# Four selective-scan image layers: convolution, four-direction scan, normalisation, gating and projection

A Trainium2 kernel in raw Bass, and a series of changes to it. Each change is traced through the code, then its result is given.

Each layer runs a loop over batch elements on every engine, and each element's scan is 16 chunks of 1024 positions, four directions by four column spans, each cut into 24 units of eight channels by 16 states. PE spreads the step sizes and inputs of a unit into PSUM, ACT turns the step sizes into decays, DVE scans, ACT keeps the carry, Pool multiplies by C and PE sums the result. While one chunk is scanned, ACT, DVE and Pool compute the next chunk's softplus in fixed slots named by `ACT_STEPS`, `REST_AT` and `POOL_STEPS`, through shared tiles such as `wz`, `az`, `rz` and `lz`. SP loads chunks and stores results from `yoA`, `yoB` and the two `xout` tiles. Order across engines comes from hand-written semaphores, most of them wrapped in `Signal`, whose `at` turns an element and a count into a wait value, with an optional start credit of 32 that lets a count be negative.

## The inputs

The reference program's inputs, by name, type and shape:

~~~text
x: float32 [8, 64, 64, 96]
L0_conv_in_proj_w: float32 [384, 96]
L0_conv_conv_w: float32 [192, 1, 3, 3]
L0_conv_conv_b: float32 [192]
L0_conv_x_proj_w: float32 [152, 192]
L0_conv_dt_projs_w: float32 [768, 6]
L0_conv_A_logs: float32 [768, 16]
L0_conv_Ds: float32 [768]
L0_conv_dt_projs_bias: float32 [768]
L0_conv_norm_w: float32 [192]
L0_conv_norm_b: float32 [192]
L0_conv_out_proj_w: float32 [96, 192]
L1_conv_in_proj_w: float32 [384, 96]
L1_conv_conv_w: float32 [192, 1, 3, 3]
L1_conv_conv_b: float32 [192]
L1_conv_x_proj_weight: float32 [4, 38, 192]
L1_conv_dt_projs_weight: float32 [4, 192, 6]
L1_conv_dt_projs_bias: float32 [4, 192]
L1_conv_A_logs: float32 [768, 16]
L1_conv_Ds: float32 [768]
L1_conv_direction_Bs: float32 [4, 16]
L1_conv_pf_w1: float32 [32, 2]
L1_conv_pf_b1: float32 [32]
L1_conv_pf_w2: float32 [4, 32]
L1_conv_pf_b2: float32 [4]
L1_conv_ln_g: float32 [192]
L1_conv_ln_b: float32 [192]
L1_conv_out_proj_w: float32 [96, 192]
L2_conv_in_proj_w: float32 [384, 96]
L2_conv_conv_w: float32 [192, 1, 3, 3]
L2_conv_conv_b: float32 [192]
L2_conv_x_proj_weight: float32 [4, 38, 192]
L2_conv_dt_projs_weight: float32 [4, 192, 6]
L2_conv_dt_projs_bias: float32 [4, 192]
L2_conv_A_logs: float32 [768, 16]
L2_conv_Ds: float32 [768]
L2_conv_ln_gamma: float32 [192]
L2_conv_ln_beta: float32 [192]
L2_conv_out_proj_w: float32 [96, 192]
L3_conv_in_proj_w: float32 [384, 96]
L3_conv_conv_w: float32 [192, 1, 3, 3]
L3_conv_conv_b: float32 [192]
L3_conv_x_proj_weight: float32 [4, 38, 192]
L3_conv_dt_projs_weight: float32 [4, 192, 6]
L3_conv_dt_projs_bias: float32 [4, 192]
L3_conv_A_logs: float32 [768, 16]
L3_conv_Ds: float32 [768]
L3_conv_ln_gamma: float32 [192]
L3_conv_ln_beta: float32 [192]
L3_conv_out_proj_w: float32 [96, 192]
~~~

## The kernel

This version passes the check below. Parts that the changes do not touch are left out, as marked.

~~~python
from contextlib import ExitStack
import numpy as np
import concourse.bass as bass
from concourse import mybir
ALU = mybir.AluOpType
ACT = mybir.ActivationFunctionType
AX_X = mybir.AxisListType.X
F32 = mybir.dt.float32
F32R = mybir.dt.float32r
U32 = mybir.dt.uint32
P = 128
HH = WW = 64
L = HH * WW
DM = 96
DI = 192
DB = DI - P
K = 4
N = 16
R = 6
XD = R + 2 * N
G8 = P // N
UN = DI // G8
UA = P // G8
CH = 1024
NC = L // CH
SL = 512
NS = L // SL
BLK = L // P
RDA = 4
RH = 8
LEAD = 5
Z_AT = (6, 16)
ACT_STEPS = {6: [("soft", 0, 0)], 8: [("split", 2), ("soft", 0, 1)], 9: [("soft", 0, 2)], 10: [("soft", 0, 3)],
             11: [("soft", 0, 4)], 16: [("soft", 1, 0)], 17: [("soft", 1, 1)], 18: [("soft", 1, 2), ("split", 0)],
             19: [("soft", 1, 3)], 20: [("split", 1)], 21: [("soft", 1, 4)]}
REST_AT, DU_B_AT, OUT_A_AT = (10, 21), 6, 22
POOL_STEPS = {7: [("split", 2)], 10: [("soft", 0, 0)], 12: [("soft", 0, 1)], 14: [("soft", 0, 2)], 15: [("split", 0)],
              18: [("split", 1)], 22: [("soft", 1, 0)], 25: [("soft", 1, 1)]}
CREDIT = 32
PADW = WW + 2
LAYERS = [
    dict(name="L0_conv", xproj="x_proj_w", dtw="dt_projs_w", g="norm_w", b="norm_b", eps=1e-6, dirs=["n", "w", "rn", "rw"]),
    dict(name="L1_conv", xproj="x_proj_weight", dtw="dt_projs_weight", g="ln_g", b="ln_b", eps=1e-5, dirs=["g"] * 4),
    dict(name="L2_conv", xproj="x_proj_weight", dtw="dt_projs_weight", g="ln_gamma", b="ln_beta", eps=1e-5, dirs=["n", "w", "rn", "rw"]),
    dict(name="L3_conv", xproj="x_proj_weight", dtw="dt_projs_weight", g="ln_gamma", b="ln_beta", eps=1e-5, dirs=["n", "rn", "w", "rw"]),
]
def unit_place(t):
    if t < UA:
        return True, t % 4, t // 4
    return False, (t - UA) % 2, (t - UA) // 2
def by_columns(ap):
    return ap.rearrange("p (h w) -> p w h", w=WW)
def span(i, n):
    return slice(i * n, (i + 1) * n) if isinstance(i, int) else bass.ds(i * n, n)
def by_order(spec):
    d = spec["dirs"]
    return list(range(K)) if d[0] == "g" else [d.index(kind) for kind in ("n", "rn", "w", "rw")]
def build(nc, B, layers, t_in, out):
    ctx = ExitStack()
    with ctx:
        def sb(name, shape, dt=F32):
            return ctx.enter_context(nc.sbuf_tensor(name, shape, dt))
        def sem(name):
            return ctx.enter_context(nc.semaphore(name))
        def dram(name, shape):
            return nc.dram_tensor(name, shape, F32, kind="Internal").ap()
# ... lines 67 to 83 left out
        V_D, V_DTB, V_CB, V_G, V_B, V_DS = 0, 4, 8, 9, 10, 13
# ... lines 85 to 98 left out
        SHARED = 36 * CH
        with nc.sbuf_tensor("split_parts", [P, 12 * CH], F32R) as parts:
# ... lines 101 to 103 left out
        def place(n, start=None):
            if start is not None:
                at[0] = start
            a = arena[:, at[0]:at[0] + n]
            at[0] += n
            return a
# ... lines 110 to 153 left out
        ps = ctx.enter_context(nc.psum_tensor("banks", [P, 8, 512], F32))
        def bank(i, rows=P, cols=512, row0=0):
            return ps[row0:row0 + rows, i, 0:cols]
# ... lines 157 to 160 left out
            def __init__(self, c, m, k):
                self.c, self.m, self.k = (c, m, k) if not isinstance(c, int) else (None, 0, c * m + k)
            def __add__(self, n):
                return Count(self.c, self.m, self.k + n) if self.c is not None else Count(0, 0, self.k + n)
            def __sub__(self, n):
                return self + -n
            def __mul__(self, n):
                return Count(self.c, self.m * n, self.k * n) if self.c is not None else Count(0, 0, self.k * n)
        class Signal:
            def __init__(self, name, per, credit=CREDIT):
                self.h, self.per, self.credit = sem(name), per, credit
            def at(self, gb, n):
                b, g0 = gb
                n = n if isinstance(n, Count) else Count(0, 0, n)
                v = g0 * self.per + n.k + self.credit
                assert v >= 0
                if n.c is not None:
                    v = n.c * n.m + v
                return b * self.per + v
        CHK = K * NC
        CONV_ENDS = [4 * (i // 3) + (1, 2, 4)[i % 3] for i in range(3 * NS // 2)]
# ... lines 182 to 206 left out
        ld_all = [Signal(f"chunk_loaded{i}", CHK // 2 * 64, 0) for i in range(2)]
        ld_mix = [Signal(f"chunk_loaded_mixed{i}", CHK // 2 * (2 + 2 * K) * 16, 0) for i in range(2)]
        ld_r = Signal("rank_loaded", CHK * 16, 0)
        dt_f = Signal("dt_spread", CHK * UN)
        du_f = Signal("du_spread", CHK * UN)
        ex = Signal("decay_ready", CHK * UN)
        dbu = Signal("dbu_ready", CHK * UN)
        sc = Signal("scanned", CHK * UN)
        ca = Signal("carry_kept", CHK * UN)
        pr = Signal("times_c", CHK * UN)
        yq = Signal("y_summed", CHK * 6)
        ev = Signal("y_out", CHK * 2)
        stA = Signal("yA_stored", CHK * 16)
        stB = Signal("yB_stored", CHK * 16)
        z_pe = Signal("z_ready", CHK * 2)
        z_act = Signal("z_taken", CHK * 2)
        sp_a = Signal("softplus_abs", CHK * 2)
        sp_e = Signal("softplus_exp", CHK * 2)
        sp_w = Signal("softplus_one_plus", CHK * 2)
        sp_l = Signal("softplus_log", CHK * 2)
        sp_r = Signal("softplus_rest", CHK * 2)
        sp_s = Signal("softplus_partial", CHK * 2)
        dt_ok = Signal("dt_ready", CHK * 2)
        du_ok = Signal("du_ready", CHK * 2)
        hi_ok = Signal("hi_ready", CHK * 3)
        lo_ok = Signal("lo_ready", CHK * 3)
# ... lines 233 to 236 left out
        zz_act = Signal("gate_ready", 2 * NS)
        mu_pe = Signal("mean_ready", NS)
        yc = Signal("y_centred", NS)
        sq_act = Signal("squares_ready", NS)
        va_pe = Signal("variance_ready", NS)
        ln_act = Signal("log_variance", NS)
        rs_act = Signal("rstd_ready", NS)
        yn = Signal("y_normed", NS)
        af = Signal("y_affine", NS)
        gt = Signal("y_gated", NS)
        op_pe = Signal("out_projected", NS)
        xo = Signal("x_out", NS)
        xo_st = [Signal(f"x_stored{i}", NS // 2 * 16) for i in range(2)]
        tk_pe = Signal("tokens_turned", BLK // 2)
        tk_cp = Signal("tokens_copied", BLK // 2)
        tk_st = Signal("tokens_stored", 4 * 16, 0)
        tg = [Signal(f"tokens_gathered{i}", K // 2 * BLK * 16, 0) for i in range(2)]
        pm_cpA = Signal("gatheredA_copied", K * NS)
        pm_cpB = Signal("gatheredB_copied", K * NS)
        ga_pe = Signal("gatheredA_turned", K * NS)
        gb_pe = Signal("gatheredB_turned", K * NS)
        yt_ld = [Signal(f"scan_y_loaded{i}", 2 * 32, 0) for i in range(2)]
        yt_pe = Signal("y_tokens_turned", K * BLK // 2)
        yt_act = Signal("y_tokens_weighted", K * BLK // 2)
        ys_st = [Signal(f"y_tokens_stored{k}", BLK * 16, 0) for k in range(K)]
# ... lines 262 to 270 left out
        def reverse(kind):
            return "r" in kind
        def stored(kind):
            return int("w" in kind)
        def place_of(c, kind):
            return c * -1 + (NC - 1) if reverse(kind) else c
        def x_tiles(tab, k):
            return (xs_one, xs_two)[k % 2 if tab else 0]
        def ln_eps(li, rows=P):
            return vecA[0:rows, 11:12] if layers[li]["eps"] == 1e-6 else vecA[0:rows, 12:13]
        def per_layer():
            for i, spec in enumerate(layers):
                yield i, spec, i * B, spec["dirs"][0] == "g"
        def loaded(eng, li, b, c, k):
            s, one = (ld_mix, (2 + 2 * K) * 16) if mixed[li] else (ld_all, 64)
            alike = sum(q == mixed[li] for q in mixed[:li])
            eng.wait_ge(s[k % 2].h, s[k % 2].at((b, alike * B), Count(c, 2 * one, (k // 2 + 1) * one)))
        def nxt(c, k):
            return (c, k + 1) if k < K - 1 else (c + 1, 0)
        def chunks(eng, body):
            with eng.Fori(0, NC - 1) as c:
                for k in range(K):
                    body(c, k, False)
            for k in range(K):
                body(NC - 1, k, k == K - 1)
        def uno(c, k, t):
            return Count(c, K * UN, k * UN + t)
        def cno(c, k):
            return Count(c, K, k)
        def passed(eng):
            eng.sem_inc(step_done[eng], 1)
        def credit(eng, *signals):
            for s in signals:
                eng.sem_inc(s.h, CREDIT)
        @block.sync
        def _(sp):
            credit(sp, *xo_st, stA, stB)
            sp.wait_ge(init_dve, 1)
            for dst, src in ((ident[:], t_in["c_ident"]), (spread, t_in["c_spread"]), (gather8[:], t_in["c_gather8"]),
                             (mean192[:], t_in["c_mean192"]), (mean3[:], t_in["c_mean3"]), (order[:], t_in["c_order"])):
                sp.dma_start(dst, src).then_inc(const_in, 16)
            for li, spec, g0, tab in per_layer():
                src_x = t_in["x"] if li == 0 else stream[li - 1]
                dst_x = out if li == len(layers) - 1 else stream[li]
                nm = spec["name"] + "_"
                if li:
                    for i in range(2):
                        sp.wait_ge(xo_st[i].h, xo_st[i].at((0, g0), 0))
                loads = [(w_in[:], t_in[nm + "in_proj_w"]),
                         (cw_rows[0:DM, :], t_in[nm + "conv_w"].unsqueeze(0).broadcast_to([DM, 9 * DI])),
# ... lines 321 to 338 left out
                def x_of(b):
                    sp.dma_start(x_in[0:DM, :], src_x[b]).then_inc(x_ld.h, 16)
                def element(b, last_one):
                    gb, tb, nb = (b, g0), (b, 0), (b, g0 - B * sum(is_tab[:li]))
                    ld = ld_mix if mixed[li] else ld_all
                    def load(c, k):
                        par = k % 2
                        sp.wait_ge(z_pe.h, z_pe.at(gb, cno(c, k) * 2))
                        passed(sp)
                        kind = spec["dirs"][k]
                        cols = span(place_of(c, kind), CH)
                        sp.dma_start(rank[0:R, :], xd_d[k, 0:R, cols]).then_inc(ld_r.h, 16)
                        sp.wait_ge(ev.h, ev.at(gb, (cno(c, k) - 1) * 2))
                        passed(sp)
                        sp.wait_ge(pr.h, pr.at(gb, (cno(c, k) - 1) * UN))
                        passed(sp)
                        sp.wait_ge(du_ok.h, du_ok.at(gb, cno(c, k) * 2))
                        passed(sp)
                        src, (xA, xB) = k if tab else stored(kind), x_tiles(tab, k)
# ... lines 358 to 368 left out
                    if tab:
                        for q in range(4):
                            blocks = slice(q * BLK // 4, (q + 1) * BLK // 4)
                            sp.wait_ge(tk_cp.h, tk_cp.at(tb, (q + 1) * BLK // 8))
                            sp.dma_start(xtok_d.rearrange("(n p) d -> p n d", p=P)[:, blocks, :],
                                         tok_x.rearrange("p (n d) -> p n d", d=DI)[:, blocks, :]).then_inc(tk_st.h, 16)
                        for k in range(K):
                            sp.wait_ge(pm_dve.h, pm_dve.at(gb, k + 1))
                            sp.wait_ge(pm_act.h, pm_act.at(gb, k + 1))
                            sp.dma_start(xs_d[k, 0:P, :], permA[k % 2]).then_inc(tab_st[k % 2].h, 16)
                            sp.dma_start(xs_d[k, P:DI, :], permB[k % 2][0:DB, :]).then_inc(tab_st[k % 2].h, 16)
                            sp.wait_ge(xp_dve.h, xp_dve.at(gb, (k + 1) * NS))
                            sp.dma_start(xd_d[k], xdt_tab[k % 2][0:XD, :]).then_inc(tab_st[k % 2].h, 16)
                        stores = [(q, tb, 96) for q in tab_st]
                    else:
                        sp.wait_ge(cv_act.h, cv_act.at(gb, 2 * NS))
                        sp.dma_start(xs_d[0, 0:P, :], xcA).then_inc(pre_st[0].h, 16)
                        sp.dma_start(xs_d[0, P:DI, :], xcB[0:DB, :]).then_inc(pre_st[0].h, 16)
                        for o in range(2):
                            if o == 1:
                                if not mixed[li]:
                                    sp.wait_ge(pre_st[0].h, pre_st[0].at(nb, 64))
                                    passed(sp)
                                    load(0, 0)
                                sp.wait_ge(pm_dve.h, pm_dve.at(gb, K))
                                sp.dma_start(xs_d[1, 0:P, :], wA).then_inc(pre_st[1].h, 16)
                                sp.wait_ge(pm_act.h, pm_act.at(gb, K))
                                sp.dma_start(xs_d[1, P:DI, :], wB[0:DB, :]).then_inc(pre_st[1].h, 16)
                            sp.wait_ge(xp_dve.h, xp_dve.at(gb, 2 * (o + 1) * NS))
                            for j, k in enumerate(by_order(spec)[2 * o:2 * o + 2]):
                                sp.dma_start(xd_d[k], xdt[o][j * XD:(j + 1) * XD, :]).then_inc(pre_st[o].h, 16)
                                if mixed[li]:
                                    sp.dma_start(xr_d[k], xdr[o][j * XD:(j + 1) * XD, :]).then_inc(xr_st.h, 16)
                        stores = [(q, nb, 64) for q in pre_st] + ([(xr_st, tb, 64)] if mixed[li] else [])
                    for q, base, n in stores:
                        sp.wait_ge(q.h, q.at(base, n))
                        passed(sp)
                    def body(c, k, last):
                        if not last:
                            load(*nxt(c, k))
                        if last:
                            sp.wait_ge(lo_ok.h, lo_ok.at(gb, CHK * 3))
                            passed(sp)
                            sp.dma_start(x_all[0:DM, :], src_x[b]).then_inc(x_again.h, 16)
                        if not tab:
                            return
                        cols = span(c, CH)
                        sp.wait_ge(ev.h, ev.at(gb, cno(c, k) * 2 + 1))
                        passed(sp)
                        sp.dma_start(y_d[k, 0:P, cols], yoA).then_inc(stA.h, 16)
                        sp.wait_ge(ev.h, ev.at(gb, cno(c, k) * 2 + 2))
                        passed(sp)
                        sp.dma_start(y_d[k, P:DI, cols], yoB[0:DB, :]).then_inc(stB.h, 16)
                    if tab or mixed[li]:
                        load(0, 0)
# ... lines 424 to 426 left out
                    if tab:
                        sp.wait_ge(stA.h, stA.at(tb, CHK * 16))
                        passed(sp)
                        sp.wait_ge(stB.h, stB.at(tb, CHK * 16))
                        passed(sp)
                        for k in range(K):
# ... lines 433 to 437 left out
                        for k in range(K):
                            if k == 2:
                                for i in range(2, K):
                                    sp.wait_ge(ys_st[i].h, ys_st[i].at(tb, BLK * 16))
                            sp.wait_ge(ys_st[k].h, ys_st[k].at(tb, BLK * 16))
                            sp.dma_start(ytok[k].rearrange("p (n d) -> p n d", d=DI),
                                         ytok_d[k].rearrange("(n p) d -> p n d", p=P)).then_inc(yr_ld.h, 16)
# ... lines 445 to 448 left out
                    for s in range(NS):
                        sp.wait_ge(xo.h, xo.at(gb, s + 1))
                        passed(sp)
                        sp.dma_start(dst_x[b][:, s * SL:(s + 1) * SL], xout[s % 2][0:DM, :]).then_inc(xo_st[s % 2].h, 16)
                x_of(0)
                if B > 1:
# ... lines 455 to 457 left out
            for i in range(2):
                sp.wait_ge(xo_st[i].h, xo_st[i].at((0, len(layers) * B), 0))
        @block.tensor
        def _(pe):
# ... lines 462 to 464 left out
            for li, spec, g0, tab in per_layer():
# ... lines 466 to 479 left out
                with pe.Fori(0, B) as b:
# ... lines 481 to 486 left out
                    def conv(i, outs):
                        if i >= 4:
                            pe.wait_ge(cv_act.h, cv_act.at(gb, CONV_ENDS[i - 4]))
                        for tap in range(9):
                            dy, dx = divmod(tap, 3)
                            for p0, m, d0, s in outs:
                                mm = pe.matmul(bank(i % 4, m, SL, p0), w_conv[:, tap * DI + d0:tap * DI + d0 + m],
                                               xn_img[:, s * rows + dy:s * rows + dy + rows, dx:dx + WW],
                                               start=tap == 0, stop=tap == 8)
                        mm.then_inc(cv_pe.h, 1)
                    def xproj(o, s, A, B):
                        i = o * NS + s
                        if i >= 4:
                            pe.wait_ge(xp_dve.h, xp_dve.at(gb, 2 * (i - 3)))
                        out_rows, w = bank(4 + i % 4, 2 * XD), slice(2 * o * XD, 2 * (o + 1) * XD)
                        pe.matmul(out_rows, w_xpA[:, w], A, start=True, stop=False)
                        pe.matmul(out_rows, w_xpB[:, w], B, start=False, stop=True).then_inc(xp_pe.h, 2)
                    def xproj_rows(pair):
                        pe.wait_ge(cv_act.h, cv_act.at(gb, CONV_ENDS[3 * pair + 2]))
                        for s in (2 * pair, 2 * pair + 1):
                            cols = slice(s * SL, (s + 1) * SL)
                            xproj(0, s, xcA[:, cols], xcB[0:DB, cols])
# ... lines 509 to 535 left out
                    for k in range(K if tab else 0):
# ... lines 537 to 539 left out
                        for m in range(NS):
# ... lines 541 to 544 left out
                            elif k:
                                pe.wait_ge(pm_dve.h, pm_dve.at(gb, k))
                                pe.wait_ge(pm_act.h, pm_act.at(gb, k))
                            for q in range(4):
# ... lines 549 to 557 left out
                        a, bb = permA[k % 2], permB[k % 2]
                        pe.wait_ge(pm_dve.h, pm_dve.at(gb, k + 1))
                        pe.wait_ge(pm_act.h, pm_act.at(gb, k + 1))
                        for s in range(NS):
# ... lines 562 to 569 left out
                    def z(c, k, half, spread_so_far):
                        if half == 0:
                            pe.wait_ge(ld_r.h, ld_r.at(gb, (cno(c, k) + 1) * 16))
                        d0, m = (0, P) if half == 0 else (P, DB)
                        pe.wait_ge(ex.h, ex.at(gb, spread_so_far))
                        for h in range(2):
                            mm = pe.matmul(ps_dt[0:m, h * SL:(h + 1) * SL], w_dt[:, k * DI + d0:k * DI + d0 + m],
                                           rank[:, h * SL:(h + 1) * SL], start=True, stop=True)
                        mm.then_inc(z_pe.h, 1)
                    def spread_rows(dst, tile, par, group, part):
                        for h in range(2):
                            for j, src in enumerate((hi[tile][par], lo[tile][par])):
                                v = (group * 4 + part) * P
                                mm = pe.matmul(dst[:, h * SL:(h + 1) * SL], spread_r[:, v:v + P],
                                               src[:, h * SL:(h + 1) * SL], start=j == 0, stop=j == 1)
                        return mm
                    def unit(c, k, t, z_before=None):
                        first, rg, part = unit_place(t)
                        u = uno(c, k, t)
                        if t == 0:
                            pe.wait_ge(lo_ok.h, lo_ok.at(gb, cno(c, k) * 3 + 2))
                        if t == UA:
                            pe.wait_ge(lo_ok.h, lo_ok.at(gb, cno(c, k) * 3 + 3))
                        for what in ("dt", "du") if z_before is None else ("du", "dt"):
                            if what == "dt":
# ... lines 595 to 602 left out
                    def quad(c, k, m):
                        pe.wait_ge(pr.h, pr.at(gb, uno(c, k, 4 * m + 4)))
                        if m == 0:
                            pe.wait_ge(ev.h, ev.at(gb, cno(c, k) * 2))
                        if m == 4:
                            pe.wait_ge(ev.h, ev.at(gb, cno(c, k) * 2 + 1))
                        for h in range(2):
                            for t in range(4 * m, 4 * m + 4):
# ... lines 611 to 614 left out
                        mm.then_inc(yq.h, 1)
                    def body(c, k, last):
                        for t in range(LEAD, UN if last else UN + LEAD):
                            if t < UN:
                                z_before = None
                                if not last and t - 1 in Z_AT:
                                    z_before = cno(*nxt(c, k)) * 2 + Z_AT.index(t - 1) + 1
                                unit(c, k, t, z_before)
                            else:
                                unit(*nxt(c, k), t - UN)
                            if not last and t in Z_AT:
                                z(*nxt(c, k), Z_AT.index(t), uno(c, k, t + 1))
                            if t >= 8 and t % 4 == 0:
                                quad(c, k, t // 4 - 2)
                        if last:
                            quad(c, k, 4)
                            quad(c, k, 5)
# ... lines 632 to 711 left out
        def _(act):
            credit(act, gn_act, cv_act, pm_act, pm_cpB, ys0, ex, ca, z_act, sp_a, sp_e, sp_w, sp_l, hi_ok,
                   zz_act, sq_act, ln_act, rs_act, af, yt_act)
            for li, spec, g0, tab in per_layer():
# ... lines 716 to 726 left out
                with act.Fori(0, B) as b:
# ... lines 728 to 735 left out
                        act.wait_ge(cv_pe.h, cv_pe.at(gb, i + 1))
                        pair, j = divmod(i, 3)
                        for p0, m, dst, vec, s in ([(0, P, xcA, vecA, 2 * pair + j)] if j < 2 else
                                                   [(q * DB, DB, xcB, vecB, 2 * pair + q) for q in range(2)]):
                            act.activation(dst[0:m, s * SL:(s + 1) * SL], bank(i % 4, m, SL, p0), ACT.Silu,
                                           bias=vec[0:m, V_CB:V_CB + 1]).then_inc(cv_act.h, 1)
                    act.wait_ge(cv_act.h, cv_act.at(gb, 2 * NS))
                    if tab:
                        for k in range(K):
                            if k >= 2:
                                act.wait_ge(tab_st[k % 2].h, tab_st[k % 2].at(tb, 48 * (k // 2)))
                            if k == 0:
                                act.wait_ge(tk_st.h, tk_st.at(tb, 64))
                            for m in range(NS):
                                act.wait_ge(gb_pe.h, gb_pe.at(tb, k * NS + m + 1))
                                act.activation(permB[k % 2][0:DB, m * SL:(m + 1) * SL], bank(2 + m % 2, DB),
                                               ACT.Copy).then_inc(pm_cpB.h, 1)
                            act.wait_ge(pm_cpB.h, pm_cpB.at(tb, (k + 1) * NS))
                            act.sem_inc(pm_act.h, 1)
                    else:
                        act.activation(wB[0:DB, :].rearrange("p (a b) -> p a b", b=HH), by_columns(xcB[0:DB, :]),
                                       ACT.Copy).then_inc(pm_act.h, K)
                        act.activation(y_sum[0], xcA, ACT.Copy, scale=vecA[:, V_DS:V_DS + 1]).then_inc(ys0.h, 1)
                        act.activation(y_sum[1][0:DB, :], xcB[0:DB, :], ACT.Copy,
                                       scale=vecB[:, V_DS:V_DS + 1]).then_inc(ys0.h, 1)
                    act.preload_act_table_set("natural_log_exp_and_others")
                    def decays(c, k, t):
                        u = uno(c, k, t)
                        act.wait_ge(dt_f.h, dt_f.at(gb, u + 1))
                        act.wait_ge(sc.h, sc.at(gb, u - RDA + 1))
                        act.activation(decay[(t) % RDA], ps_dt, ACT.Exp,
                                       scale=a_neg[:, k * UN + t:k * UN + t + 1]).then_inc(ex.h, 1)
                    def keep(c, k, t):
                        act.wait_ge(sc.h, sc.at(gb, uno(c, k, t) + 1))
                        end = 0 if reverse(spec["dirs"][k]) else CH - 1
                        act.activation(carry[:, k * UN + t:k * UN + t + 1], state[t % RH][:, end:end + 1],
                                       ACT.Copy).then_inc(ca.h, 1)
                    def soft(c, k, half, step):
                        m, vec = (P, vecA) if half == 0 else (DB, vecB)
                        n = cno(c, k) * 2 + half
                        bias = vec[:, V_DTB + k:V_DTB + k + 1]
                        if step == 0:
                            act.wait_ge(z_pe.h, z_pe.at(gb, n + 1))
                            act.wait_ge(sp_r.h, sp_r.at(gb, n))
                            act.wait_ge(sp_l.h, sp_l.at(gb, n))
                            act.activation(wz[0:m, :], ps_dt[0:m, :], ACT.Identity, bias=bias).then_inc(z_act.h, 1)
                        elif step == 1:
                            act.wait_ge(z_act.h, z_act.at(gb, n + 1))
                            act.wait_ge(lo_ok.h, lo_ok.at(gb, cno(c, k) * 3 + half - 1))
                            act.activation(rz[half][0:m, :], wz[0:m, :], ACT.Relu)
                            act.activation(az[half][0:m, :], wz[0:m, :], ACT.Abs).then_inc(sp_a.h, 1)
                        elif step == 2:
                            act.wait_ge(sp_a.h, sp_a.at(gb, n + 1))
                            act.activation(az[half][0:m, :], az[half][0:m, :], ACT.Exp, scale=-1.0).then_inc(sp_e.h, 1)
                        elif step == 3:
                            act.wait_ge(sp_e.h, sp_e.at(gb, n + 1))
                            act.activation(wz[0:m, :], az[half][0:m, :], ACT.Identity, bias=1.0).then_inc(sp_w.h, 1)
                        else:
                            act.wait_ge(sp_w.h, sp_w.at(gb, n + 1))
                            act.wait_ge(dt_ok.h, dt_ok.at(gb, n))
                            act.activation(lz[0:m, :], wz[0:m, :], ACT.Ln).then_inc(sp_l.h, 1)
                    def split(c, k, i):
                        s = (dt_ok, du_ok, du_ok)[i]
                        act.wait_ge(s.h, s.at(gb, cno(c, k) * 2 + (1, 1, 2)[i]))
                        act.activation(hi[("dtA", "duA", "mixB")[i]][k % 2], (rz[0], az[0], rz[1])[i], ACT.Copy).then_inc(hi_ok.h, 1)
                    def body(c, k, last):
                        for t in range(LEAD, UN + (2 if last else LEAD)):
                            if t < UN:
                                decays(c, k, t)
                            elif not last:
                                decays(*nxt(c, k), t - UN)
                            if t - 2 < UN:
                                keep(c, k, t - 2)
                            else:
                                keep(*nxt(c, k), t - 2 - UN)
                            for what, *args in ACT_STEPS.get(t, ()):
                                if args == [2]:
                                    split(c, k, 2)
                                elif not last:
                                    (soft if what == "soft" else split)(*nxt(c, k), *args)
                    if tab:
                        for q in tab_st:
                            act.wait_ge(q.h, q.at(tb, 96))
                    for step in range(5):
                        soft(0, 0, 0, step)
                    act.wait_ge(xp_dve.h, xp_dve.at(gb, K * NS))
                    act.wait_ge(pm_dve.h, pm_dve.at(gb, K))
                    if not tab:
                        act.wait_ge(pre_st[0].h, pre_st[0].at(nb, 64))
                    split(0, 0, 0)
                    split(0, 0, 1)
                    for step in range(5):
                        soft(0, 0, 1, step)
                    if not tab:
                        act.wait_ge(pre_st[1].h, pre_st[1].at(nb, 64))
                    for t in range(LEAD):
                        decays(0, 0, t)
                        if t >= 2:
                            keep(0, 0, t - 2)
                    chunks(act, body)
                    if tab:
                        for i in range(K * BLK // 2):
                            k, m = divmod(i, BLK // 2)
                            if m == 0 and k >= 2:
                                act.wait_ge(ys_st[k % 2].h, ys_st[k - 2].at(tb, BLK * 16))
                            act.wait_ge(yt_pe.h, yt_pe.at(tb, i + 1))
                            for q in range(2):
                                blk = 2 * m + q
                                ins = act.activation(tok_o[k % 2][:, blk * DI:(blk + 1) * DI], ps[:, i % 4, q * DI:(q + 1) * DI],
                                                     ACT.Copy, scale=w_pos[:, k * BLK + blk:k * BLK + blk + 1])
                            ins.then_inc(yt_act.h, 1)
                        act.wait_ge(yb_cp.h, yb_cp.at(tb, 2 * NS))
                    act.wait_ge(pr.h, pr.at(gb, CHK * UN))
                    for i in range(3 * NS // 2):
                        act.wait_ge(zz_pe.h, zz_pe.at(gb, i + 1))
                        pair, j = divmod(i, 3)
                        zA, zB = gates_tab if tab else gates
# ... lines 853 to 881 left out
        def _(dve):
# ... lines 883 to 892 left out
            for li, spec, g0, tab in per_layer():
# ... lines 894 to 910 left out
                    dve.wait_ge(setup_dve, 2)
                    dve.tensor_tensor(lg[1], lg[0], red[0].unsqueeze(2).broadcast_to([P, P, K]), ALU.subtract).then_inc(setup_dve, 1)
                    dve.wait_ge(setup_exp, exps + 1)
                    dve.tensor_reduce(red[1], lg[1], AX_X, ALU.add).then_inc(setup_dve, 1)
                    dve.wait_ge(setup_dve, 4)
                    dve.reciprocal(red[2], red[1]).then_inc(setup_dve, 1)
                    dve.wait_ge(setup_dve, 5)
                    for k in range(K):
                        dve.tensor_tensor(w_pos[:, k * BLK:(k + 1) * BLK], lg[1][:, k * BLK:(k + 1) * BLK, k],
                                          red[2][:, k * BLK:(k + 1) * BLK], ALU.mult).then_inc(wts_ok, 1)
                with dve.Fori(0, B) as b:
                    gb, tb, nb = (b, g0), (b, 0), (b, g0 - B * sum(is_tab[:li]))
                    for i in range(2):
                        dve.wait_ge(xo_st[i].h, xo_st[i].at(gb, 0))
                    dve.wait_ge(x_ld.h, x_ld.at(gb, 16))
                    for s in range(NS):
                        dve.bn_stats(gn_s[:, 6 * s:6 * s + 6], x_in[0:DM, s * SL:(s + 1) * SL]).then_inc(gn_dve.h, 1)
                    dve.wait_ge(gn_dve.h, gn_dve.at(gb, 8))
                    passed(dve)
                    dve.bn_aggr(gn_v[:, 0:2], gn_s[:]).then_inc(gn_dve.h, 1)
                    dve.wait_ge(gn_dve.h, gn_dve.at(gb, 9))
                    dve.wait_ge(gn_pe.h, gn_pe.at(gb, 1))
                    dve.tensor_tensor(gn_v[:, 2:3], gn_v[:, 0:1], ps[0:DM, 0, 0:1], ALU.subtract).then_inc(gn_dve.h, 1)
                    dve.tensor_copy(gn_v[:, 4:5], ps[0:DM, 0, 0:1]).then_inc(gn_dve.h, 1)
                    dve.wait_ge(gn_dve.h, gn_dve.at(gb, 11))
                    dve.scalar_tensor_tensor(gn_v[:, 3:4], gn_v[:, 2:3], gn_v[:, 2:3], gn_v[:, 1:2], ALU.mult, ALU.add).then_inc(gn_dve.h, 1)
# ... lines 937 to 944 left out
                    if tab:
                        for k in range(K):
                            if k >= 2:
                                dve.wait_ge(tab_st[k % 2].h, tab_st[k % 2].at(tb, 48 * (k // 2)))
                            if k == 0:
                                dve.wait_ge(tk_st.h, tk_st.at(tb, 64))
                            for m in range(NS):
                                dve.wait_ge(ga_pe.h, ga_pe.at(tb, k * NS + m + 1))
# ... lines 953 to 959 left out
                    else:
                        for i in range(2 * NS):
# ... lines 962 to 970 left out
                            if i == NS - 1:
                                dve.wait_ge(cv_act.h, cv_act.at(gb, 2 * NS))
                                dve.tensor_copy(wA.rearrange("p (a b) -> p a b", b=HH), by_columns(xcA)).then_inc(pm_dve.h, K)
                    dve.wait_ge(ca.h, ca.at(gb, 0))
                    dve.memset(carry[:], 0.0).then_inc(cz.h, 1)
                    dve.wait_ge(cz.h, cz.at(gb, 1))
                    def unit(c, k, t):
# ... lines 978 to 982 left out
                        dve.wait_ge(ex.h, ex.at(gb, u + 1))
                        dve.wait_ge(yq.h, yq.at(gb, cno(c, k) * 6 + (t // 4 - 1)))
                        dve.wait_ge(dbu.h, dbu.at(gb, u + 1))
                        col = k * UN + t
# ... lines 987 to 989 left out
                    def out_y(c, k, half):
# ... lines 991 to 997 left out
                        else:
                            dve.wait_ge(ys0.h, ys0.at(nb, 2))
                            dve.wait_ge(ev.h, ev.at(gb, n * 2))
                            lines = span(place_of(c, kind), CH // WW)
# ... lines 1002 to 1004 left out
                    def rest(c, k, half):
                        n, m = cno(c, k) * 2 + half, (P, DB)[half]
                        dve.wait_ge(sp_w.h, sp_w.at(gb, n + 1))
                        dve.scalar_tensor_tensor(az[half][0:m, :], wz[0:m, :], -1.0, az[half][0:m, :], ALU.add, ALU.subtract).then_inc(sp_r.h, 1)
                    def du_b(c, k):
                        dve.wait_ge(dt_ok.h, dt_ok.at(gb, cno(c, k) * 2 + 2))
                        loaded(dve, li, b, c, k)
                        dve.tensor_tensor(rz[1][DB:P, :], rz[1][0:DB, :], x_tiles(tab, k)[1][0:DB, :], ALU.mult).then_inc(du_ok.h, 1)
                    def norm_again(dst):
                        dve.wait_ge(x_again.h, x_again.at(gb, 16))
                        dve.wait_ge(du_f.h, du_f.at(gb, (CHK - 1) * UN))
                        dve.tensor_scalar(dst[0:DM, :], x_all[0:DM, :], gn_v[:, 4:5], gn_v[:, 7:8],
                                          ALU.subtract, ALU.mult).then_inc(xg_ok.h, 1)
                    def body(c, k, last):
                        for t in range(LEAD, UN if last else UN + LEAD):
                            if t < UN:
                                unit(c, k, t)
                            else:
                                unit(*nxt(c, k), t - UN)
                            if not last:
                                if t == REST_AT[0]:
                                    rest(*nxt(c, k), 0)
                                if t == REST_AT[1]:
                                    rest(*nxt(c, k), 1)
                            if t == DU_B_AT:
                                du_b(c, k)
                            if t == OUT_A_AT:
                                out_y(c, k, 0)
                            if last and t == 16 and not tab:
                                norm_again(xg)
                        out_y(c, k, 1)
# ... lines 1036 to 1054 left out
                    for s in range(NS + 4):
# ... lines 1056 to 1069 left out
                        if 0 <= o < NS:
                            dve.wait_ge(op_pe.h, op_pe.at(gb, o + 1))
                            dve.wait_ge(xo_st[o % 2].h, xo_st[o % 2].at(gb, o // 2 * 16))
                            dve.tensor_tensor(xout[o % 2][0:DM, :], x_all[0:DM, o * SL:(o + 1) * SL], bank(4 + o % 2, DM), ALU.add).then_inc(xo.h, 1)
        @block.gpsimd
        def _(pool):
            credit(pool, xz, pr, sp_s, dt_ok, du_ok, lo_ok, gt)
            pool.wait_ge(const_in, 96)
            for li, spec, g0, tab in per_layer():
                pool.wait_ge(wts_ok, ready[li])
                with pool.Fori(0, B) as b:
# ... lines 1081 to 1084 left out
                    if tab:
                        pool.wait_ge(tk_st.h, tk_st.at(tb, 64))
                        for k in range(K):
                            if k >= 2:
# ... lines 1089 to 1096 left out
                    def unit(c, k, t):
                        pool.wait_ge(ca.h, ca.at(gb, uno(c, k, t) + 1))
                        pool.tensor_tensor(state[t % RH], state[t % RH], ct[k % 2], ALU.mult).then_inc(pr.h, 1)
                    def soft(c, k, half, step):
                        m, n = (P, DB)[half], cno(c, k) * 2 + half
                        if step == 0:
                            pool.wait_ge(sp_r.h, sp_r.at(gb, n + 1))
                            pool.tensor_tensor(rz[half][0:m, :], rz[half][0:m, :], az[half][0:m, :], ALU.subtract).then_inc(sp_s.h, 1)
                        elif step == 1:
                            pool.wait_ge(sp_l.h, sp_l.at(gb, n + 1))
                            pool.wait_ge(sp_s.h, sp_s.at(gb, n + 1))
                            pool.tensor_tensor(rz[half][0:m, :], rz[half][0:m, :], lz[0:m, :], ALU.add).then_inc(dt_ok.h, 1)
                        else:
                            pool.wait_ge(dt_ok.h, dt_ok.at(gb, n + 1))
                            loaded(pool, li, b, c, k)
                            pool.tensor_tensor(az[half][0:m, :], rz[half][0:m, :], x_tiles(tab, k)[0], ALU.mult).then_inc(du_ok.h, 1)
                    def split(c, k, i):
                        tile = ("dtA", "duA", "mixB")[i]
                        pool.wait_ge(hi_ok.h, hi_ok.at(gb, cno(c, k) * 3 + i + 1))
                        pool.tensor_tensor(lo[tile][k % 2], (rz[0], az[0], rz[1])[i], hi[tile][k % 2].bitcast(F32),
                                           ALU.subtract).then_inc(lo_ok.h, 1)
                    def body(c, k, last):
                        for t in range(LEAD, UN if last else UN + LEAD):
                            if t < UN:
                                unit(c, k, t)
                            else:
                                unit(*nxt(c, k), t - UN)
                            for what, *args in POOL_STEPS.get(t, ()):
                                if args == [2]:
                                    split(c, k, 2)
                                elif not last:
                                    (soft if what == "soft" else split)(*nxt(c, k), *args)
# ... lines 1129 to 1214 left out
def kernel(**inputs):
# ... lines 1216 to 1219 left out
    for name, a in {**{n: laid_out(n, v) for n, v in inputs.items()}, **constants()}.items():
        arrays["in_" + name] = a
        t_in[name] = nc.dram_tensor("in_" + name, a.shape, mybir.dt.from_np(a.dtype), kind="ExternalInput").ap()
    B = arrays["in_x"].shape[0]
    out = nc.dram_tensor("out_x", [B, DM, L], F32, kind="ExternalOutput").ap()
# ... lines 1225 to 1228 left out
~~~

## The check

Each version is built for the chip and then run in the instruction-level simulator with its race detector on. The run must end, and the outputs must be finite and agree with the reference within bounds. A version can fail by a data race (a PSUM bank conflict among them), a semaphore race, a deadlock, NaN or inf, wrong values, a read of memory that it has not written, or a refusal by the build. The simulator fills memory that was never written with NaN and refuses most reads of bytes that still belong to an earlier tile.

## Change 1, to the kernel above

~~~diff
--- before.py
+++ after.py
@@ -745,7 +745,7 @@
                             if k >= 2:
                                 act.wait_ge(tab_st[k % 2].h, tab_st[k % 2].at(tb, 48 * (k // 2)))
                             if k == 0:
-                                act.wait_ge(tk_st.h, tk_st.at(tb, 64))
+                                act.wait_ge(tk_st.h, tk_st.at(tb, 16))
                             for m in range(NS):
                                 act.wait_ge(gb_pe.h, gb_pe.at(tb, k * NS + m + 1))
                                 act.activation(permB[k % 2][0:DB, m * SL:(m + 1) * SL], bank(2 + m % 2, DB),
@@ -781,7 +781,7 @@
                             act.activation(wz[0:m, :], ps_dt[0:m, :], ACT.Identity, bias=bias).then_inc(z_act.h, 1)
                         elif step == 1:
                             act.wait_ge(z_act.h, z_act.at(gb, n + 1))
-                            act.wait_ge(lo_ok.h, lo_ok.at(gb, cno(c, k) * 3 + half - 1))
+                            act.wait_ge(lo_ok.h, lo_ok.at(gb, cno(c, k) * 3))
                             act.activation(rz[half][0:m, :], wz[0:m, :], ACT.Relu)
                             act.activation(az[half][0:m, :], wz[0:m, :], ACT.Abs).then_inc(sp_a.h, 1)
                         elif step == 2:
@@ -798,6 +798,9 @@
                         s = (dt_ok, du_ok, du_ok)[i]
                         act.wait_ge(s.h, s.at(gb, cno(c, k) * 2 + (1, 1, 2)[i]))
                         act.activation(hi[("dtA", "duA", "mixB")[i]][k % 2], (rz[0], az[0], rz[1])[i], ACT.Copy).then_inc(hi_ok.h, 1)
+                    steps = {6: (soft, 0, 0), 7: (soft, 0, 1), 8: (soft, 0, 2), 9: (soft, 0, 3), 10: (soft, 0, 4),
+                             12: (soft, 1, 0), 13: (soft, 1, 1), 14: (soft, 1, 2), 15: (soft, 1, 3), 19: (soft, 1, 4),
+                             20: (split, 0), 21: (split, 1), 26: (split, 2)}
                     def body(c, k, last):
                         for t in range(LEAD, UN + (2 if last else LEAD)):
                             if t < UN:
@@ -808,26 +811,18 @@
                                 keep(c, k, t - 2)
                             else:
                                 keep(*nxt(c, k), t - 2 - UN)
-                            for what, *args in ACT_STEPS.get(t, ()):
-                                if args == [2]:
-                                    split(c, k, 2)
-                                elif not last:
-                                    (soft if what == "soft" else split)(*nxt(c, k), *args)
-                    if tab:
-                        for q in tab_st:
-                            act.wait_ge(q.h, q.at(tb, 96))
-                    for step in range(5):
-                        soft(0, 0, 0, step)
+                            if not last and t in steps:
+                                fn, *args = steps[t]
+                                fn(*nxt(c, k), *args)
                     act.wait_ge(xp_dve.h, xp_dve.at(gb, K * NS))
-                    act.wait_ge(pm_dve.h, pm_dve.at(gb, K))
-                    if not tab:
-                        act.wait_ge(pre_st[0].h, pre_st[0].at(nb, 64))
-                    split(0, 0, 0)
-                    split(0, 0, 1)
-                    for step in range(5):
-                        soft(0, 0, 1, step)
-                    if not tab:
-                        act.wait_ge(pre_st[1].h, pre_st[1].at(nb, 64))
+                    for q, base, n in ([(q, tb, 96) for q in tab_st] if tab else
+                                       [(q, nb, 64) for q in pre_st] + ([(xr_st, tb, 64)] if mixed[li] else [])):
+                        act.wait_ge(q.h, q.at(base, n))
+                    for half in range(2):
+                        for step in range(5):
+                            soft(0, 0, half, step)
+                        for i in ((0, 1), (2,))[half]:
+                            split(0, 0, i)
                     for t in range(LEAD):
                         decays(0, 0, t)
                         if t >= 2:
@@ -837,7 +832,7 @@
                         for i in range(K * BLK // 2):
                             k, m = divmod(i, BLK // 2)
                             if m == 0 and k >= 2:
-                                act.wait_ge(ys_st[k % 2].h, ys_st[k - 2].at(tb, BLK * 16))
+                                act.wait_ge(ys_st[k % 2].h, ys_st[k % 2].at(tb, k // 2 * BLK * 16))
                             act.wait_ge(yt_pe.h, yt_pe.at(tb, i + 1))
                             for q in range(2):
                                 blk = 2 * m + q
~~~

The change reschedules ACT's `soft` and `split` steps, including `split` 2 in the prologue and at slot 26, and rewrites several ACT waits. Two things are to be checked: whether DVE's `du_b` can raise `du_ok` without work that ACT issues after `split` 2, and whether `tok_x` has been fully stored before ACT writes `permB` behind `tk_st` at 16.

`du_ok` rises twice per chunk, its period being `CHK * 2`: once in Pool's `soft` step 2 for half 0 and once in DVE's `du_b`. `split(0, 0, 2)` waits for count 2, so it needs `du_b(0, 0)`. DVE calls that at `DU_B_AT`, slot 6, behind `unit(0, 0, 5)` and `unit(0, 0, 6)`, whose line `dve.wait_ge(ex.h, ex.at(gb, u + 1))` asks for 6 and 7 decays. ACT's `decays` raises `ex`, and the prologue's `decays(0, 0, t)` loop now stands below `split(0, 0, 2)`.

So ACT holds for `du_ok` 2 with 1 present, and DVE holds for `ex`, to which ACT has added nothing in this element. Neither can move, and the kernel deadlocks. Slot 26 has the same circle, with the next chunk's decays issued only through unit 2.

SP makes four stores of `tok_x`, each adding 16 to `tk_st`. Count 16 is one store's worth, so this wait alone no longer shows `tok_x` stored. Pool still waits for 64, and whether ACT's next wait, on `gb_pe`, carries that order lies in lines left out. The changed wait stands in the `tab` branch; `LAYERS[0]` starts with "n" and never leaves its prologue.

Verdict: it deadlocks.

Result: the version deadlocked.

~~~text
DeadlockException: Deadlock detected!
simulate(): machine quiescent with 23 timeline(s) still parked — deadlock:
  core 0 I-187: parked on SemWait { wait: SyncWait { sync_type: semaphore, id: 155, ant_name: Some("du_ready"), wait_mode: sem_ge_reg, wait_value: None, wait_reg: Some("SP_tmp_161") }, receive_overhead_ns: 0 }
  core 0 I-19388: parked on SemWait { wait: SyncWait { sync_type: semaphore, id: 155, ant_name: Some("du_ready"), wait_mode: sem_ge_reg, wait_value: None, wait_reg: Some("Activation_tmp_19370") }, receive_overhead_ns: 8 }
  core 0 I-3692: parked on DeviceAcquire { device: Engine { engine: PE, component: WAIT_STAGE }, role: OTHER, parts: DeviceParts { mask: 65535, mode: 0 } }
[cut]
~~~

## Change 2, to the kernel above

~~~diff
--- before.py
+++ after.py
@@ -30,8 +30,8 @@
 RH = 8
 LEAD = 5
 Z_AT = (6, 16)
-ACT_STEPS = {6: [("soft", 0, 0)], 8: [("split", 2), ("soft", 0, 1)], 9: [("soft", 0, 2)], 10: [("soft", 0, 3)],
-             11: [("soft", 0, 4)], 16: [("soft", 1, 0)], 17: [("soft", 1, 1)], 18: [("soft", 1, 2), ("split", 0)],
+ACT_STEPS = {6: [("soft", 0, 0)], 8: [("split", 2)], 9: [("soft", 0, 1)], 10: [("soft", 0, 2)], 11: [("soft", 0, 3)],
+             12: [("soft", 0, 4)], 16: [("soft", 1, 0)], 17: [("soft", 1, 1)], 18: [("soft", 1, 2), ("split", 0)],
              19: [("soft", 1, 3)], 20: [("split", 1)], 21: [("soft", 1, 4)]}
 REST_AT, DU_B_AT, OUT_A_AT = (10, 21), 6, 22
 POOL_STEPS = {7: [("split", 2)], 10: [("soft", 0, 0)], 12: [("soft", 0, 1)], 14: [("soft", 0, 2)], 15: [("split", 0)],
@@ -216,8 +216,8 @@
         pr = Signal("times_c", CHK * UN)
         yq = Signal("y_summed", CHK * 6)
         ev = Signal("y_out", CHK * 2)
-        stA = Signal("yA_stored", CHK * 16)
-        stB = Signal("yB_stored", CHK * 16)
+        stA = Signal("yA_stored", CHK * 16, 0)
+        stB = Signal("yB_stored", CHK * 16, 0)
         z_pe = Signal("z_ready", CHK * 2)
         z_act = Signal("z_taken", CHK * 2)
         sp_a = Signal("softplus_abs", CHK * 2)
@@ -246,7 +246,7 @@
         gt = Signal("y_gated", NS)
         op_pe = Signal("out_projected", NS)
         xo = Signal("x_out", NS)
-        xo_st = [Signal(f"x_stored{i}", NS // 2 * 16) for i in range(2)]
+        xo_st = [Signal(f"x_stored{i}", NS // 2 * 16, 0) for i in range(2)]
         tk_pe = Signal("tokens_turned", BLK // 2)
         tk_cp = Signal("tokens_copied", BLK // 2)
         tk_st = Signal("tokens_stored", 4 * 16, 0)
@@ -304,7 +304,6 @@
                 eng.sem_inc(s.h, CREDIT)
         @block.sync
         def _(sp):
-            credit(sp, *xo_st, stA, stB)
             sp.wait_ge(init_dve, 1)
             for dst, src in ((ident[:], t_in["c_ident"]), (spread, t_in["c_spread"]), (gather8[:], t_in["c_gather8"]),
                              (mean192[:], t_in["c_mean192"]), (mean3[:], t_in["c_mean3"]), (order[:], t_in["c_order"])):
~~~

The change runs ACT's `soft` steps 1 to 4 for half 0 one slot later and removes the credit on `stA`, `stB` and `xo_st`, in their declarations and on the sync engine. Two things are to be checked: whether every `stA`, `stB` and `xo_st` wait value matches the stores completed by then, and whether `sp_w` can arrive while DVE waits in `rest`.

`Signal.at` adds `self.credit` to each wait, and the removed call had raised the same four semaphores by 32. Both terms become 0, so each wait passes after an unchanged number of stores. Credit matters only where a wait value would otherwise be negative, which `assert v >= 0` refuses. Each `xo_st` gets 4 stores of 16 per element, its period of 64, and its printed waits use the counts 0 and `o // 2 * 16`, from 0 to 48. `stA` and `stB` get 16 stores of 16, their period of 256, and SP waits for `CHK * 16`. `yoA` and `yoB` are single tiles, so refilling one for chunk n takes n stores, 16n, starting at 0.

DVE enters `rest` after `unit(c, k, 10)`, with 11 scans of the chunk issued. ACT raises `sp_w` in step 3, now slot 11, behind `decays(c, k, 11)` and `keep(c, k, 9)`, which need 8 and 10 scans. PE's unit 11 spreads "dt" before "du", so `dt_f` 12 precedes the data that DVE's unit 11 takes. `sp_w` therefore arrives while DVE waits.

Verdict: it passes the check.

Result: the version passed the check.

## Change 3, on top of change 2

~~~diff
--- before.py
+++ after.py
@@ -246,7 +246,7 @@
         gt = Signal("y_gated", NS)
         op_pe = Signal("out_projected", NS)
         xo = Signal("x_out", NS)
-        xo_st = [Signal(f"x_stored{i}", NS // 2 * 16, 0) for i in range(2)]
+        xo_st = [Signal(f"x_stored{i}", NS // 2 * 16) for i in range(2)]
         tk_pe = Signal("tokens_turned", BLK // 2)
         tk_cp = Signal("tokens_copied", BLK // 2)
         tk_st = Signal("tokens_stored", 4 * 16, 0)
@@ -304,6 +304,7 @@
                 eng.sem_inc(s.h, CREDIT)
         @block.sync
         def _(sp):
+            credit(sp, *xo_st, stA, stB)
             sp.wait_ge(init_dve, 1)
             for dst, src in ((ident[:], t_in["c_ident"]), (spread, t_in["c_spread"]), (gather8[:], t_in["c_gather8"]),
                              (mean192[:], t_in["c_mean192"]), (mean3[:], t_in["c_mean3"]), (order[:], t_in["c_order"])):
~~~

The change gives `xo_st` its default credit again and restores the sync engine's `credit` call for `xo_st`, `stA` and `stB`. Two things are to be checked: whether the waits on `stA` and `stB` pass only after the stores of `yoA` and `yoB` they count, and whether the `xo_st` wait values match the increments it receives.

`stA` and `stB` are declared with credit 0 in the version it starts from, so `at` adds no credit to their waits. The restored `credit(sp, *xo_st, stA, stB)` raises both by `CREDIT`, 32, which equals two stores of 16. Every wait through `stA.at` can thus pass up to two stores early. `yoA` is one tile: `out_y` on DVE fills it for each chunk of a `tab` layer, `ev` is raised, and SP stores it. A wait for the n stores ahead of chunk n asks for 16n, which the semaphore reaches after n - 2. For chunk 15 that is 240 = 32 + 13 * 16, so the store of chunk 14 can still be reading `yoA` when DVE overwrites it.

SP's later wait for `CHK * 16`, 256, is also met by 14 stores, a second fault; it follows all the chunks, so the overwrite comes first.

`xo_st` has credit 32 in its declaration and receives 32. Each of the two gets 4 stores of 16 per element, its period of 64, so those waits match. The race is on `yoA`, a data race.

Verdict: it fails with a data race.

Result: the version failed with a data race.

~~~text
RaceCondition: Single-core race (core 0)
WRITE(y_sumA) without proper synchronization with prior op READ(y_sumA) that updates yA_stored to 272, but this WRITE only waited on yA_stored >= 256. The prior op is SDMA packets on HWDGE queue of SP (qSPDynamicHW) engines 0,1,2,3,4,5,6,7,8,9,10,11,12,13,14,15 (#969 on engine 0).
Prior Instruction I-1201 :  SP DMACopy out=[dt.float32@y_by_direction_set+1575936:[[4096, 128], [1, 1024]]] in=[dt.float32@y_sumA_set+1024:[[4096, 128], [1, 1024]]] queue=qSPDynamicHW mode=Copy oob_is_err=True cce_op=AluOpType.bypass single_packet=False ant_dge_precooked=True  update:S[yA_stored]+=16
[cut]
~~~

## Change 4, to the kernel above

~~~diff
--- before.py
+++ after.py
@@ -30,8 +30,8 @@
 RH = 8
 LEAD = 5
 Z_AT = (6, 16)
-ACT_STEPS = {6: [("soft", 0, 0)], 8: [("split", 2), ("soft", 0, 1)], 9: [("soft", 0, 2)], 10: [("soft", 0, 3)],
-             11: [("soft", 0, 4)], 16: [("soft", 1, 0)], 17: [("soft", 1, 1)], 18: [("soft", 1, 2), ("split", 0)],
+ACT_STEPS = {6: [("soft", 0, 0)], 8: [("split", 2)], 9: [("soft", 0, 1)], 10: [("soft", 0, 2)], 11: [("soft", 0, 3)],
+             12: [("soft", 0, 4)], 16: [("soft", 1, 0)], 17: [("soft", 1, 1)], 18: [("soft", 1, 2), ("split", 0)],
              19: [("soft", 1, 3)], 20: [("split", 1)], 21: [("soft", 1, 4)]}
 REST_AT, DU_B_AT, OUT_A_AT = (10, 21), 6, 22
 POOL_STEPS = {7: [("split", 2)], 10: [("soft", 0, 0)], 12: [("soft", 0, 1)], 14: [("soft", 0, 2)], 15: [("split", 0)],
~~~

The change moves ACT's `soft` steps 1 to 4 for half 0 one slot later, leaving `split` 2 alone at slot 8. Two things are to be checked: whether ACT can reach step 3 at slot 11 while DVE waits for `sp_w` in `rest` after slot 10, and whether `wz` is overwritten for half 1 only after its half 0 readers finish.

DVE calls `rest(*nxt(c, k), 0)` after `unit(c, k, 10)`, so scans 0 to 10 of the chunk are issued before it waits for `sp_w`. ACT's slot 11 starts with `decays(c, k, 11)`, which needs `sc` at 8 of this chunk, and `keep(c, k, 9)`, which needs 10; both are within 11. The `dt_f` count of 12 comes from PE's unit 11, where "dt" goes before "du" and ahead of the quad at slot 12. `split` 2 at slot 8 needs `du_b`, which DVE issued at slot 6. Step 3 then follows steps 1 and 2 from slots 9 and 10, so ACT reaches it.

`wz` for half 0 is read by step 1, by `rest` and by step 4's `Ln`, now at slot 12. Half 1 overwrites it in step 0 at slot 16. With n = 2 * chunk + 1, that step waits for `sp_r` and `sp_l` at n, so half 0's `rest` and `Ln` have both completed. Step 3 itself overwrites `wz` only behind `sp_a` and `sp_e`, after step 1's reads. Both places hold.

Verdict: it passes the check.

Result: the version passed the check.
